# A change to a kernel

A Trainium2 kernel in raw Bass. Each change is traced through the code before it is run; then its result is given, and at the end why.

## The inputs

From the reference program:

~~~python
kernel_name = 'mk_xattn_seq_d4_seqx_r4_6c2546'
~~~

The reference program's inputs, by name, type and shape:

~~~text
x: float32 [16, 128, 256]
ctx_1024: float32 [16, 128, 256]
mask_BxS2_ik1: int32 [16, 128]
mask_1x1xSxS2_fk1: float32 [1, 1, 128, 128]
mask_Bx1x1xS2_fk0: float32 [16, 1, 1, 128]
mask_SxS_bk1: bool [128, 128]
L0_xattn_Wq: float32 [256, 256]
L0_xattn_Wk: float32 [256, 256]
L0_xattn_Wv: float32 [256, 256]
L0_xattn_Wo: float32 [256, 256]
L0_xattn_W1: float32 [256, 1024]
L0_xattn_b1: float32 [1024]
L0_xattn_W2: float32 [1024, 256]
L0_xattn_b2: float32 [256]
L0_xattn_ln1_g: float32 [256]
L0_xattn_ln1_b: float32 [256]
L0_xattn_ln2_g: float32 [256]
L0_xattn_ln2_b: float32 [256]
L1_xattn_ln1_g: float32 [256]
L1_xattn_ln1_b: float32 [256]
L1_xattn_ln2_g: float32 [256]
L1_xattn_ln2_b: float32 [256]
L1_xattn_ln3_g: float32 [256]
L1_xattn_ln3_b: float32 [256]
L1_xattn_a1_wq: float32 [256, 256]
L1_xattn_a1_wk: float32 [256, 256]
L1_xattn_a1_wv: float32 [256, 256]
L1_xattn_a1_wo: float32 [256, 256]
L1_xattn_a1_bo: float32 [256]
L1_xattn_a2_wq: float32 [256, 256]
L1_xattn_a2_wk: float32 [256, 256]
L1_xattn_a2_wv: float32 [256, 256]
L1_xattn_a2_wo: float32 [256, 256]
L1_xattn_a2_bo: float32 [256]
L1_xattn_ff_w1: float32 [256, 2048]
L1_xattn_ff_b1: float32 [2048]
L1_xattn_ff_w2: float32 [1024, 256]
L1_xattn_ff_b2: float32 [256]
L1_xattn_d_q1: float32 [1]
L1_xattn_d_k1: float32 [1]
L1_xattn_d_v1: float32 [1]
L1_xattn_d_w1: float32 [1]
L1_xattn_d_q2: float32 [1]
L1_xattn_d_k2: float32 [1]
L1_xattn_d_v2: float32 [1]
L1_xattn_d_w2: float32 [1]
L2_xattn_mha1_wq: float32 [256, 256]
L2_xattn_mha1_bq: float32 [256]
L2_xattn_mha1_wk: float32 [256, 256]
L2_xattn_mha1_bk: float32 [256]
L2_xattn_mha1_wv: float32 [256, 256]
L2_xattn_mha1_bv: float32 [256]
L2_xattn_mha1_wo: float32 [256, 256]
L2_xattn_mha1_bo: float32 [256]
L2_xattn_mha2_wq: float32 [256, 256]
L2_xattn_mha2_bq: float32 [256]
L2_xattn_mha2_wk: float32 [256, 256]
L2_xattn_mha2_bk: float32 [256]
L2_xattn_mha2_wv: float32 [256, 256]
L2_xattn_mha2_bv: float32 [256]
L2_xattn_mha2_wo: float32 [256, 256]
L2_xattn_mha2_bo: float32 [256]
L2_xattn_ffn_w1: float32 [256, 1024]
L2_xattn_ffn_b1: float32 [1024]
L2_xattn_ffn_w2: float32 [1024, 256]
L2_xattn_ffn_b2: float32 [256]
L2_xattn_ln1_g: float32 [256]
L2_xattn_ln1_b: float32 [256]
L2_xattn_ln2_g: float32 [256]
L2_xattn_ln2_b: float32 [256]
L2_xattn_ln3_g: float32 [256]
L2_xattn_ln3_b: float32 [256]
L3_xattn_ca_qw: float32 [256, 256]
L3_xattn_ca_qb: float32 [256]
L3_xattn_ca_kw: float32 [256, 256]
L3_xattn_ca_kb: float32 [256]
L3_xattn_ca_vw: float32 [256, 256]
L3_xattn_ca_vb: float32 [256]
L3_xattn_ca_ow: float32 [256, 256]
L3_xattn_ca_ob: float32 [256]
L3_xattn_sa_qw: float32 [256, 256]
L3_xattn_sa_qb: float32 [256]
L3_xattn_sa_kw: float32 [256, 256]
L3_xattn_sa_kb: float32 [256]
L3_xattn_sa_vw: float32 [256, 256]
L3_xattn_sa_vb: float32 [256]
L3_xattn_sa_ow: float32 [256, 256]
L3_xattn_sa_ob: float32 [256]
L3_xattn_w1: float32 [256, 1024]
L3_xattn_b1: float32 [1024]
L3_xattn_w2: float32 [1024, 256]
L3_xattn_b2: float32 [256]
L3_xattn_ln1_g: float32 [256]
L3_xattn_ln1_b: float32 [256]
L3_xattn_ln2_g: float32 [256]
L3_xattn_ln2_b: float32 [256]
L3_xattn_ln3_g: float32 [256]
L3_xattn_ln3_b: float32 [256]
~~~

## The kernel

This version passes the check below. Parts that the changes do not touch are left out, as marked.

~~~python
import concourse.bass as bass
from concourse import mybir
from contextlib import ExitStack
FP32 = mybir.dt.float32
BF16 = mybir.dt.bfloat16
ALU = mybir.AluOpType
ACT = mybir.ActivationFunctionType
AX = mybir.AxisListType
B, S, D, H, FF = 16, 128, 256, 16, 1024
DH = D // H
P = 128
C = D // P
G = 4
NG = B // G
T = G * S
FC = FF // P
HC = H // C
HALF = HC // 2
U = G * C
MAGIC = 12582912.0
STEPS = [
    [("ctx", {}), ("stage", {}), ("tin", {}), ("local", {}), ("out", {"w": "Wo"}),
     ("norm", {"eps": 1e-5}), ("post", {"g": "L0_ln1_g", "b": "L0_ln1_b"}), ("tin", {"g": "L0_ln1_g", "b": "L0_ln1_b"}),
     ("bias", {"v": "L0_b2"}), ("ffn", {"w1": "W1", "b1": "L0_b1", "w2": "W2", "act": "relu"}),
     ("norm", {"eps": 1e-5}), ("post", {"g": "L0_ln2_g", "b": "L0_ln2_b"})],
    [("ctx", {}),
     ("norm", {"eps": 1e-5}), ("tin", {"g": "L1_ln1_g", "b": "L1_ln1_b"}), ("bias", {"v": "L1_a1_bo"}),
     ("att", {"w": "a1_w%s", "src": "self", "quant": 0}), ("out", {"w": "a1_wo"}),
     ("norm", {"eps": 1e-5}), ("tin", {"g": "L1_ln2_g", "b": "L1_ln2_b"}), ("bias", {"v": "L1_a2_bo"}),
     ("att", {"w": "a2_w%s", "src": "ctx", "quant": 1}), ("out", {"w": "a2_wo"}),
     ("norm", {"eps": 1e-5}), ("tin", {"g": "L1_ln3_g", "b": "L1_ln3_b"}), ("bias", {"v": "L1_ff_b2"}),
     ("ffn", {"w1": "ff_w1", "b1": "L1_ff_b1", "w2": "ff_w2", "act": "geglu"})],
    [("ctx", {}), ("stage", {}), ("tin", {}), ("bias", {"v": "L2_mha1_bo"}),
     ("att", {"w": "mha1_w%s", "src": "self", "b": "L2_mha1_b%s", "mask": "look"}), ("out", {"w": "mha1_wo"}),
     ("norm", {"eps": 1e-6}), ("post", {"g": "L2_ln1_g", "b": "L2_ln1_b"}), ("tin", {"g": "L2_ln1_g", "b": "L2_ln1_b"}),
     ("bias", {"v": "L2_mha2_bo"}),
     ("att", {"w": "mha2_w%s", "src": "ctx", "b": "L2_mha2_b%s", "mask": "pad"}), ("out", {"w": "mha2_wo"}),
     ("norm", {"eps": 1e-6}), ("post", {"g": "L2_ln2_g", "b": "L2_ln2_b"}), ("tin", {"g": "L2_ln2_g", "b": "L2_ln2_b"}),
     ("bias", {"v": "L2_ffn_b2"}), ("ffn", {"w1": "ffn_w1", "b1": "L2_ffn_b1", "w2": "ffn_w2", "act": "relu"}),
     ("norm", {"eps": 1e-6}), ("post", {"g": "L2_ln3_g", "b": "L2_ln3_b"})],
    [("ctx", {}),
     ("norm", {"eps": 1e-5}), ("tin", {"g": "L3_ln1_g", "b": "L3_ln1_b"}), ("bias", {"v": "L3_ca_ob"}),
     ("att", {"w": "ca_%sw", "src": "ctx", "b": "L3_ca_%sb"}), ("out", {"w": "ca_ow"}),
     ("norm", {"eps": 1e-5}), ("tin", {"g": "L3_ln2_g", "b": "L3_ln2_b"}), ("bias", {"v": "L3_sa_ob"}),
     ("att", {"w": "sa_%sw", "src": "self", "b": "L3_sa_%sb", "mask": "drop"}), ("out", {"w": "sa_ow"}),
     ("norm", {"eps": 1e-5}), ("tin", {"g": "L3_ln3_g", "b": "L3_ln3_b"}), ("bias", {"v": "L3_b2"}),
     ("ffn", {"w1": "w1", "b1": "L3_b1", "w2": "w2", "act": "gelu"})],
]
NL = len(STEPS)
def events_of(kind, arg):
    ev = [kind]
    if kind in ("stage", "norm"):
        ev.append("xn")
    if kind in ("out", "ffn"):
        ev.append("yadd")
    if kind == "att" and "quant" in arg:
        ev.append("qatt")
    if kind == "att" and "mask" in arg:
        ev.append("matt")
    if kind == "ffn" and arg["act"] == "geglu":
        ev.append("geglu")
    return ev
KINDS = ["ctx", "stage", "norm", "xn", "tin", "bias", "local", "att", "qatt", "matt", "out", "ffn", "geglu", "yadd", "post"]
PER_PASS = {k: [sum(k in events_of(*s) for s in layer) for layer in STEPS] for k in KINDS}
BEFORE = {k: [NG * sum(PER_PASS[k][:n]) for n in range(NL + 1)] for k in KINDS}
def layer_weights():
    def dd(names, pre):
        return [(n, pre + n, D, D) for n in names]
    return [
        dd(["Wq", "Wk", "Wv", "Wo"], "L0_xattn_") + [("W1", "L0_xattn_W1", D, FF), ("W2", "L0_xattn_W2", FF, D)],
        dd(["a1_wq", "a1_wk", "a1_wv", "a1_wo", "a2_wq", "a2_wk", "a2_wv", "a2_wo"], "L1_xattn_")
        + [("ff_w1", "L1_xattn_ff_w1", D, 2 * FF), ("ff_w2", "L1_xattn_ff_w2", FF, D)],
        dd(["mha1_wq", "mha1_wk", "mha1_wv", "mha1_wo", "mha2_wq", "mha2_wk", "mha2_wv", "mha2_wo"], "L2_xattn_")
        + [("ffn_w1", "L2_xattn_ffn_w1", D, FF), ("ffn_w2", "L2_xattn_ffn_w2", FF, D)],
        dd(["ca_qw", "ca_kw", "ca_vw", "ca_ow", "sa_qw", "sa_kw", "sa_vw", "sa_ow"], "L3_xattn_")
        + [("w1", "L3_xattn_w1", D, FF), ("w2", "L3_xattn_w2", FF, D)],
    ]
WEIGHTS = layer_weights()
COLUMNS = [("L0_ln1_g", D), ("L0_ln1_b", D), ("L0_b1", FF)] \
    + [(f"L1_ln{n}_{v}", D) for n in (1, 2, 3) for v in "gb"] + [("L1_ff_b1", 2 * FF)] \
    + [(f"L2_mha{n}_b{v}", D) for n in (1, 2) for v in "qk"] + [(f"L2_ln{n}_{v}", D) for n in (1, 2) for v in "gb"] \
    + [("L2_ffn_b1", FF)] \
    + [(f"L3_{n}_{v}b", D) for n in ("ca", "sa") for v in "qk"] + [(f"L3_ln{n}_{v}", D) for n in (1, 2, 3) for v in "gb"] \
    + [("L3_b1", FF)]
ROWS = ["L0_ln1_g", "L0_ln1_b", "L0_b2", "L0_ln2_g", "L0_ln2_b", "L1_a1_bo", "L1_a2_bo", "L1_ff_b2",
        "L2_mha1_bo", "L2_mha1_bv", "L2_ln1_g", "L2_ln1_b", "L2_mha2_bo", "L2_mha2_bv", "L2_ln2_g", "L2_ln2_b",
        "L2_ffn_b2", "L2_ln3_g", "L2_ln3_b", "L3_ca_ob", "L3_ca_vb", "L3_sa_ob", "L3_sa_vb", "L3_b2"]
DELTAS = ["d_q1", "d_k1", "d_v1", "d_w1", "d_q2", "d_k2", "d_v2", "d_w2"]
def program(nc, a, out):
    ctx = ExitStack()
    with ctx:
        def sb(name, shape, dt=FP32):
            return ctx.enter_context(nc.sbuf_tensor(name, shape, dt))
        def sem(name):
            return ctx.enter_context(nc.semaphore(name))
        w_slot = [sb("w_slot0", [P, C * 4 * 2 * D + 2 * C * FF]), sb("w_slot1", [P, C * 8 * D + C * 2 * FF + FC * D])]
        x_all = sb("x_all", [P, B, D])
        xn = sb("xn", [P, G, D])
        ctx_in = sb("ctx_in", [P, G, D])
        hT = sb("hT", [P, C, T])
        cT = sb("cT", [P, C, T])
        QT = sb("QT", [P, C, T])
        KT = sb("KT", [P, C, T])
        V = sb("V", [P, G, H, DH + 1])
        O = sb("O", [P, G, D])
        QTb = sb("QTb", [P, C, T], BF16)
        KTb = sb("KTb", [P, C, T], BF16)
        Vb = sb("Vb", [P, G, D], BF16)
        work = sb("work", [P, 8192])
        ident = sb("ident", [P, P])
        ident_b = sb("ident_b", [P, P], BF16)
        own_head = sb("own_head", [P, HC])
        own_head_b = sb("own_head_b", [P, HC], BF16)
        vrows = sb("vrows", [P, P])
        vcols = sb("vcols", [P, P])
        vcols_q = sb("vcols_q", [P, P])
        rows = sb("rows", [P, len(ROWS), D])
        look = sb("look", [P, S])
        pad = sb("pad", [P, B, S])
        drop_in = sb("drop_in", [P, S], mybir.dt.uint8)
        drop = sb("drop", [P, S])
        seen = sb("seen", [P, S])
        live = sb("live", [P, 3])
        keep_in = sb("keep_in", [P, B], mybir.dt.int32)
        keep = sb("keep", [P, B])
        deltas = sb("deltas", [P, 8])
        rdeltas = sb("rdeltas", [P, 8])
        score_scale = sb("score_scale", [P, 2])
        out_scale = sb("out_scale", [P, 2])
        neg_half = sb("neg_half", [P, G])
        stats = sb("stats", [P, G, 6])
        meanvar = sb("meanvar", [P, G, 2])
        vareps = sb("vareps", [P, G])
        rstd = sb("rstd", [P, G])
        rowmax = sb("rowmax", [P, 2, H])
        rowsum = sb("rowsum", [P, 2, H])
        rowinv = sb("rowinv", [P, 2, H])
        oinv = sb("oinv", [P, 2, H])
        E = sb("E", [P, 2, D])
        UN = HC * S
        prob = [work[:, UN * n:UN * (n + 1)] for n in range(4)]
        KB = [work[:, UN * (4 + n):UN * (5 + n)] for n in range(2)]
        PT = [work[:, UN * (6 + n):UN * (7 + n)] for n in range(2)]
        KBb = [k[:, 0:UN // 2].bitcast(BF16) for k in KB]
        PTb = [p[:, 0:UN // 2].bitcast(BF16) for p in PT]
        probb = [p[:, UN // 2:UN].bitcast(BF16) for p in PT]
        hid = work[:, 0:FC * T].rearrange("p (c t) -> p c t", c=FC)
        gate = [work[:, FC * T + n * T:FC * T + (n + 1) * T] for n in range(2)]
        prod = [work[:, 2048 * n:2048 * (n + 1)] for n in range(4)]
        OT = sb("OT", [P, C, T])
        ps = ctx.enter_context(nc.psum_tensor("ps", [P, 8, 512], FP32))
        def bank(n, width=512):
            return ps[:, n, 0:width]
        names = """live_step waits_passed x_loaded ctx_loaded vrows_loaded rows_loaded small_loaded stored
            ident_zeroed ident_ready own_zeroed own_half own_ready consts_ready vcols_ps vcols_ready tables_ready
            ctx_ps ctx_ready xn_ready tin_ps hT_ready stats_ready moments_ready eps_added rstd_ready
            scaled_in post_done bias_done yadd_done y_ps
            q_ps k_ps v_ps q_ready k_ready v_ready quant_a quant_b KB_ready scores_ps masked max_ready shifted exp_ready
            sum_ready inv_ready weighted rounded prob_ready PT_ps PT_ready o_ps oinv_ready o_ready ot_ps ot_ready
# ... lines 160 to 162 left out
        s = {n: sem(n) for n in names}
        w_att = [sem(f"w_att{n}") for n in range(NL)]
        w_ffn = [sem(f"w_ffn{n}") for n in range(NL)]
        def use(kind, layer, g, k):
            n = PER_PASS[kind][layer]
            return g * n + (BEFORE[kind][layer] + k)
        weight = []
        for layer in range(NL):
            at, table = 0, {}
            for name, arg, k, n in WEIGHTS[layer]:
# ... lines 173 to 181 left out
        def col(name, c, table=vcols):
            return table[:, col_at[name][0] + c:col_at[name][0] + c + 1]
        def row(name):
            return rows[:, ROWS.index(name), :]
        def src_of(name):
            return a[name[0:3] + "xattn_" + name[3:]]
        def numbered(layer):
            n = {k: 0 for k in KINDS}
            for kind, arg in STEPS[layer]:
                yield kind, arg, dict(n)
                for e in events_of(kind, arg):
                    n[e] += 1
        def x_of(g, j):
            return x_all[:, bass.ds(g * G + j, 1), :]
        def wait_apart(eng, signal, value):
            eng.wait_ge(signal, value)
            eng.sem_inc(s["waits_passed"], 1)
        N_SMALL = 4 + len(DELTAS)
        block = ctx.enter_context(nc.Block())
        @block.sync
        def _(sp):
# ... lines 203 to 205 left out
            def load_weights(layer):
                for name, arg, k, n in WEIGHTS[layer]:
                    done = w_att[layer] if n == D and k == D else w_ffn[layer]
                    sp.dma_start(weight[layer][name], a[arg].rearrange("(c p) n -> p c n", p=P)).then_inc(done, 16)
            def load_ctx_at(t, g):
                sp.wait_ge(s["ctx_ps"], t * C)
                sp.dma_start(ctx_in[:, :, :], ctx_view[:, bass.ds(g * G, G), :]).then_inc(s["ctx_loaded"], 16)
# ... lines 213 to 227 left out
            load_weights(1)
            with sp.Fori(1, NG) as g:
                load_ctx_at(g, g)
                sp.wait_ge(s["xn_ready"], G * (use("xn", 0, g, 0) - PER_PASS["xn"][0] + 1))
                sp.dma_start(x_all[:, bass.ds(g * G, G), :], x_view[:, bass.ds(g * G, G), :]).then_inc(s["x_loaded"], 16)
            load_ctx_at(NG, 0)
            for layer in range(1, NL):
                with sp.Fori(1, NG - 1) as g:
                    load_ctx_at(g + layer * NG, g)
                if layer + 1 < NL:
                    sp.wait_ge(s["yadd_done"], G * BEFORE["yadd"][layer])
                    load_weights(layer + 1)
                load_ctx_at(NG - 1 + layer * NG, NG - 1)
                if layer + 1 < NL:
                    load_ctx_at((layer + 1) * NG, 0)
            with sp.Fori(0, NG) as g:
                sp.wait_ge(s["yadd_done"], G * use("yadd", NL - 1, g, PER_PASS["yadd"][NL - 1]))
                sp.dma_start(out_view[:, bass.ds(g * G, G), :], x_all[:, bass.ds(g * G, G), :]).then_inc(s["stored"], 16)
            sp.wait_ge(s["stored"], 16 * NG)
        @block.tensor
        def _(pe):
            def product(dst, lhsT, rhs, chunks):
                for c in range(chunks):
                    mm = pe.matmul(dst, lhsT(c), rhs(c), start=(c == 0), stop=(c == chunks - 1))
                return mm
            def tok(j):
                return slice(j * S, (j + 1) * S)
            def ctx_step(layer, g):
                pe.wait_ge(s["ctx_loaded"], 16 * (use("ctx", layer, g, 0) + 1))
                for c in range(C):
                    for j in range(G):
                        mm = pe.transpose(bank(2 + c)[:, tok(j)], ctx_in[:, j, c * P:(c + 1) * P], ident[:, :])
                    mm.then_inc(s["ctx_ps"], 1)
            def tin_step(layer, g, n):
                pe.wait_ge(s["xn_ready"], G * use("xn", layer, g, n["xn"]))
                for c in range(C):
                    for j in range(G):
                        mm = pe.transpose(bank(c)[:, tok(j)], xn[:, j, c * P:(c + 1) * P], ident[:, :])
                    mm.then_inc(s["tin_ps"], 1)
            def local_step(layer, g, n):
                w = weight[layer]
                pe.wait_ge(s["hT_ready"], C * use("tin", layer, g, n["tin"]))
                pe.wait_ge(s["ctx_ready"], C * (use("ctx", layer, g, 0) + 1))
                for j in range(G):
                    product(bank(2 * j)[:, 0:D], lambda c: hT[:, c, tok(j)], lambda c: w["Wq"][:, c, :], C)
                    product(bank(2 * j)[:, D:2 * D], lambda c: cT[:, c, tok(j)], lambda c: w["Wk"][:, c, :], C)
                    product(bank(2 * j + 1)[:, 0:D], lambda c: cT[:, c, tok(j)], lambda c: w["Wv"][:, c, :], C)\
                        .then_inc(s["loc_ps"], 1)
# ... lines 276 to 293 left out
                def scores(u):
                    j, c = u // C, u % C
                    if u == 0:
                        pe.wait_ge(s["q_ready"], C * (att + 1))
                        pe.wait_ge(s["k_ready"], C * (att + 1))
                    pe.wait_ge(s["KB_ready"], U * att + u + 1)
                    if u >= C:
                        pe.wait_ge(s["shifted"], U * att + u - C + 1)
                    for half in range(2):
                        mm = pe.matmul(bank(2 * c + half), q_at[:, c, tok(j)],
                                       k_at[u % 2][:, half * 512:(half + 1) * 512], start=True, stop=True)
                    mm.then_inc(s["scores_ps"], 1)
# ... lines 306 to 312 left out
                    for half in range(2):
                        if u >= 1:
                            pe.wait_ge(s["PT_ready"], 2 * (U * att + u - 1) + half + 1)
                        for h in range(HALF):
                            cols = slice((half * HALF + h) * S, (half * HALF + h + 1) * S)
                            if quant:
                                mm = pe.transpose(bank(4 + half).bitcast(BF16)[:, h * S:(h + 1) * S], probb[u % 2][:, cols], eye[:, :])
                            else:
                                mm = pe.transpose(bank(4 + half)[:, h * S:(h + 1) * S], prob[u % 4][:, cols], eye[:, :])
                        mm.then_inc(s["PT_ps"], 1)
                def values(u):
                    j, c = u // C, u % C
                    pe.wait_ge(s["PT_ready"], 2 * (U * att + u + 1))
                    if j >= 2 and c == 0:
                        pe.wait_ge(s["o_ready"], G * (use("out", layer, g, n["out"])) + j - 1)
                    for h in range(HC):
                        hh = c * HC + h
                        rhs = Vb[:, j, hh * DH:(hh + 1) * DH] if quant else V[:, j, hh, :]
                        lhsT = (PTb if quant else PT)[u % 2][:, h * S:(h + 1) * S]
                        mm = pe.matmul(bank(6 + j % 2)[:, hh * width:(hh + 1) * width], lhsT, rhs, start=True, stop=True)
                    mm.then_inc(s["o_ps"], 1)
                lag = 3 if quant else 2
                for i in range(U + lag + 1):
                    if i < U:
                        scores(i)
                    if 0 <= i - lag < U:
                        turn(i - lag)
                    if 0 <= i - lag - 1 < U:
                        values(i - lag - 1)
            def out_step(layer, g, n, arg):
                k = use("out", layer, g, n["out"])
                y = use("yadd", layer, g, n["yadd"])
                pe.wait_ge(s["o_ready"], G * (k + 1))
                for j in range(G):
                    for c in range(C):
                        mm = pe.transpose(bank(j)[:, c * P:(c + 1) * P], O[:, j, c * P:(c + 1) * P], ident[:, :])
                    mm.then_inc(s["ot_ps"], 1)
                for j in range(G):
                    pe.wait_ge(s["ot_ready"], G * k + j + 1)
                    product(bank(4 + j)[:, 0:D], lambda c: OT[:, c, tok(j)], lambda c: weight[layer][arg["w"]][:, c, :], C)\
                        .then_inc(s["y_ps"], 1)
            def ffn_step(layer, g, n, arg):
                w1, w2 = weight[layer][arg["w1"]], weight[layer][arg["w2"]]
                k = use("ffn", layer, g, n["ffn"])
                pe.wait_ge(s["hT_ready"], C * use("tin", layer, g, n["tin"]))
                for f in range(FC):
                    if arg["act"] == "geglu":
                        if f >= 2:
                            pe.wait_ge(s["hid_ready"], FC * k + f - 1)
                        product(bank(2 * (f % 2) + 1), lambda c: w1[:, c, FF + f * P:FF + (f + 1) * P], lambda c: hT[:, c, :], C)\
                            .then_inc(s["gate_ps"], 1)
                        product(bank(2 * (f % 2)), lambda c: w1[:, c, f * P:(f + 1) * P], lambda c: hT[:, c, :], C)\
                            .then_inc(s["hid_ps"], 1)
                    else:
                        if f >= 4:
                            pe.wait_ge(s["hid_ready"], FC * k + f - 3)
                        product(bank(f % 4), lambda c: w1[:, c, f * P:(f + 1) * P], lambda c: hT[:, c, :], C)\
                            .then_inc(s["hid_ps"], 1)
                pe.wait_ge(s["hid_ready"], FC * (k + 1))
                for j in range(G):
                    product(bank(4 + j)[:, 0:D], lambda f: hid[:, f, tok(j)], lambda f: w2[:, f, :], FC).then_inc(s["y_ps"], 1)
            pe.wait_ge(s["ident_ready"], 2)
            pe.wait_ge(s["vrows_loaded"], 16 * len(COLUMNS))
            pe.transpose(bank(0)[:, 0:n_cols], vrows[0:n_cols, :], ident[0:n_cols, 0:n_cols]).then_inc(s["vcols_ps"], 1)
            pe.wait_ge(s["tables_ready"], 1)
            for layer in range(NL):
                n_att = sum(1 for w in WEIGHTS[layer] if w[2] == D and w[3] == D)
                pe.wait_ge(w_att[layer], 16 * n_att)
                pe.wait_ge(w_ffn[layer], 16 * (len(WEIGHTS[layer]) - n_att))
                with pe.Fori(0, NG) as g:
                    for kind, arg, n in numbered(layer):
                        if kind == "ctx":
                            ctx_step(layer, g)
                        elif kind == "tin":
                            tin_step(layer, g, n)
                        elif kind == "local":
                            local_step(layer, g, n)
                        elif kind == "att":
                            att_step(layer, g, n, arg)
                        elif kind == "out":
                            out_step(layer, g, n, arg)
                        elif kind == "ffn":
                            ffn_step(layer, g, n, arg)
        @block.scalar
        def _(act):
            def tok(j):
                return slice(j * S, (j + 1) * S)
            def ctx_step(layer, g):
                k = use("ctx", layer, g, 0)
                for c in range(C):
                    act.wait_ge(s["ctx_ps"], C * k + c + 1)
                    act.activation(cT[:, c, :], bank(2 + c), ACT.Copy).then_inc(s["ctx_ready"], 1)
            def stage_step(layer, g, n):
                act.wait_ge(s["x_loaded"], 16 * (g + 1) if layer == 0 else 16 * NG)
                act.wait_ge(s["yadd_done"], G * use("yadd", layer, g, 0))
                act.wait_ge(s["post_done"], G * use("post", layer, g, 0))
                act.activation(xn[:, :, :], x_all[:, bass.ds(g * G, G), :], ACT.Copy).then_inc(s["xn_ready"], G)
            def tin_step(layer, g, n, arg):
                k = use("tin", layer, g, n["tin"])
                for c in range(C):
                    act.wait_ge(s["tin_ps"], C * k + c + 1)
                    if arg:
                        act.activation(hT[:, c, :], bank(c), ACT.Identity, bias=col(arg["b"], c), scale=col(arg["g"], c))\
                            .then_inc(s["hT_ready"], 1)
                    else:
                        act.activation(hT[:, c, :], bank(c), ACT.Copy).then_inc(s["hT_ready"], 1)
            def local_step(layer, g, n):
                k = use("local", layer, g, 0)
                for j in range(G):
                    act.wait_ge(s["loc_ps"], G * k + j + 1)
                    act.activation(KT[:, j // 2, (j % 2) * D:(j % 2 + 1) * D], bank(2 * j)[:, D:2 * D], ACT.Copy,
                                   scale=keep[:, bass.ds(g * G + j, 1)]).then_inc(s["locK_ready"], 1)
                    act.activation(QT[:, j // 2, (j % 2) * D:(j % 2 + 1) * D], bank(2 * j)[:, 0:D], ACT.Copy)\
                        .then_inc(s["locQ_ready"], 1)
                    act.activation(V.rearrange("p g h d -> p (g h d)")[:, j * D:(j + 1) * D], bank(2 * j + 1)[:, 0:D], ACT.Copy)\
                        .then_inc(s["locV_ready"], 1)
                for j in range(G):
                    act.wait_ge(s["E_shift"], G * k + j + 1)
                    act.activation(E[:, j % 2, :], E[:, j % 2, :], ACT.Exp).then_inc(s["E_exp"], 1)
            def att_step(layer, g, n, arg):
                quant = "quant" in arg
                att = use("att", layer, g, n["att"])
                if not quant:
                    scale = float(DH) ** -0.5
                    for c in range(C):
                        act.wait_ge(s["q_ps"], C * att + c + 1)
                        act.activation(QT[:, c, :], bank(c), ACT.Identity, bias=col(arg["b"] % "q", c, vcols_q), scale=scale)\
                            .then_inc(s["q_ready"], 1)
                    for c in range(C):
                        act.wait_ge(s["k_ps"], C * att + c + 1)
                        act.activation(KT[:, c, :], bank(2 + c), ACT.Identity, bias=col(arg["b"] % "k", c))\
                            .then_inc(s["k_ready"], 1)
                def exps(u):
                    act.wait_ge(s["shifted"], U * att + u + 1)
                    scale = score_scale[:, arg["quant"]:arg["quant"] + 1] if quant else 1.0
                    act.activation(prob[u % 4], prob[u % 4], ACT.Exp, scale=scale).then_inc(s["exp_ready"], 1)
                def integers(u):
                    qatt = use("qatt", layer, g, n["qatt"])
                    act.wait_ge(s["rounded"], U * qatt + u + 1)
                    if u >= 2:
                        act.wait_ge(s["PT_ps"], 2 * (U * att + u - 1))
                    act.activation(probb[u % 2], prob[u % 4], ACT.Copy, bias=-MAGIC).then_inc(s["prob_ready"], 1)
                def copies(u):
                    if u >= 2:
                        act.wait_ge(s["o_ps"], U * att + u - 1)
                    for half in range(2):
                        act.wait_ge(s["PT_ps"], 2 * (U * att + u) + half + 1)
                        if quant:
                            act.activation(PTb[u % 2][:, half * 512:(half + 1) * 512], bank(4 + half).bitcast(BF16)[:, 0:512], ACT.Copy)\
                                .then_inc(s["PT_ready"], 1)
                        else:
                            act.activation(PT[u % 2][:, half * 512:(half + 1) * 512], bank(4 + half), ACT.Copy)\
                                .then_inc(s["PT_ready"], 1)
                for i in range(U + 3):
                    if i < U:
                        exps(i)
                    if quant and 0 <= i - 2 < U:
                        integers(i - 2)
                    if 0 <= i - (3 if quant else 2) < U:
                        copies(i - (3 if quant else 2))
            def out_step(layer, g, n):
                k = use("out", layer, g, n["out"])
                for j in range(G):
                    act.wait_ge(s["ot_ps"], G * k + j + 1)
                    act.activation(OT[:, :, tok(j)], bank(j)[:, 0:D].rearrange("p (c t) -> p c t", c=C), ACT.Copy)\
                        .then_inc(s["ot_ready"], 1)
            def ffn_step(layer, g, n, arg):
                k = use("ffn", layer, g, n["ffn"])
                if arg["act"] == "geglu":
                    kg = use("geglu", layer, g, 0)
                    for f in range(FC):
                        act.wait_ge(s["gate_ps"], FC * kg + f + 1)
                        if f >= 2:
                            act.wait_ge(s["hid_ready"], FC * k + f - 1)
                        act.activation(gate[f % 2], bank(2 * (f % 2) + 1), ACT.Gelu, bias=col(arg["b1"], FC + f))\
                            .then_inc(s["gate_ready"], 1)
                    return
                func = ACT.Relu if arg["act"] == "relu" else ACT.Gelu
                for f in range(FC):
                    act.wait_ge(s["hid_ps"], FC * k + f + 1)
                    act.activation(hid[:, f, :], bank(f % 4), func, bias=col(arg["b1"], f)).then_inc(s["hid_ready"], 1)
            act.wait_ge(s["tables_ready"], 1)
            for layer in range(NL):
                with act.Fori(0, NG) as g:
                    for kind, arg, n in numbered(layer):
                        if kind == "ctx":
                            ctx_step(layer, g)
                        elif kind == "stage":
                            stage_step(layer, g, n)
# ... lines 502 to 512 left out
        def _(dve):
            def norm_step(layer, g, n):
                k = use("norm", layer, g, n["norm"])
                dve.wait_ge(s["yadd_done"], G * use("yadd", layer, g, n["yadd"]))
                wait_apart(dve, s["post_done"], G * use("post", layer, g, n["post"]))
                for j in range(G):
                    dve.bn_stats(stats[:, j, :], x_of(g, j)).then_inc(s["stats_ready"], 1)
# ... lines 520 to 526 left out
            def yadd_step(layer, g, n):
                y = use("yadd", layer, g, n["yadd"])
                for j in range(G):
                    dve.wait_ge(s["y_ps"], G * y + j + 1)
                    if n["bias"]:
                        dve.wait_ge(s["bias_done"], G * use("bias", layer, g, n["bias"]) - G + j + 1)
                    else:
                        dve.wait_ge(s["xn_ready"], G * use("xn", layer, g, n["xn"]))
                    dve.tensor_tensor(x_of(g, j), bank(4 + j)[:, 0:D].unsqueeze(1), x_of(g, j), ALU.add).then_inc(s["yadd_done"], 1)
            def local_step(layer, g, n):
                k = use("local", layer, g, 0)
# ... lines 538 to 557 left out
                def weights_of(j):
                    e = E[:, j % 2, :].rearrange("p (x y) -> p x y", x=DH)
                    dve.wait_ge(s["E_exp"], G * k + j + 1)
                    dve.tensor_reduce(rowsum[:, 0, :], e, AX.X, ALU.add).then_inc(s["E_sum"], 1)
                    dve.wait_ge(s["E_sum"], G * k + j + 1)
                    dve.reciprocal(rowinv[:, 0, :], rowsum[:, 0, :]).then_inc(s["E_inv"], 1)
                    dve.wait_ge(s["E_inv"], G * k + j + 1)
                    dve.tensor_tensor(e, e, rowinv[:, 0, :].unsqueeze(2).broadcast_to([P, DH, DH]), ALU.mult)\
                        .then_inc(s["E_ready"], 1)
                def mixes(j):
                    for half in range(2):
                        dve.wait_ge(s["prodB"], 2 * (G * k + j) + half + 1)
                        dve.tensor_reduce(O[:, j, half * P:(half + 1) * P], prod[2 + half].rearrange("p (e y) -> p e y", y=DH),
                                          AX.X, ALU.add).then_inc(s["o_ready" if half else "locO_part"], 1)
# ... lines 572 to 578 left out
            def att_step(layer, g, n, arg):
# ... lines 580 to 583 left out
                def quantise(dst, scratch, src, delta, at, done):
                    dve.tensor_scalar(scratch, src, rdeltas[:, delta:delta + 1], -128.0, ALU.mult, ALU.max).then_inc(s["quant_a"], 1)
                    dve.wait_ge(s["quant_a"], at + 1)
                    dve.tensor_scalar(scratch, scratch, 127.0, MAGIC, ALU.min, ALU.add).then_inc(s["quant_b"], 1)
                    dve.wait_ge(s["quant_b"], at + 1)
                    dve.tensor_scalar(dst, scratch, MAGIC, None, ALU.subtract).then_inc(done, 1)
# ... lines 590 to 629 left out
                def sums(u):
                    dw = 4 * arg["quant"] + 3
                    pr = prob[u % 4].rearrange("p (h k) -> p h k", h=HC)
                    dve.wait_ge(s["exp_ready"], U * att + u + 1)
                    dve.tensor_reduce(rowsum[:, u % 2, 0:HC], pr, AX.X, ALU.add).then_inc(s["sum_ready"], 1)
                    dve.wait_ge(s["sum_ready"], U * qatt + u + 1)
                    dve.reciprocal(rowinv[:, u % 2, 0:HC], rowsum[:, u % 2, 0:HC]).then_inc(s["inv_ready"], 1)
                    dve.wait_ge(s["inv_ready"], 2 * (U * qatt + u) + 1)
                    if u >= 2:
                        dve.wait_ge(s["weighted"], U * qatt + u - 1)
                    dve.tensor_scalar(oinv[:, u % 2, 0:HC], rowinv[:, u % 2, 0:HC], rdeltas[:, dw:dw + 1], None, ALU.mult)\
                        .then_inc(s["inv_ready"], 1)
                def round_weights(u):
                    dve.wait_ge(s["weighted"], U * qatt + u + 1)
                    dve.tensor_scalar(prob[u % 4], prob[u % 4], 255.0, MAGIC, ALU.min, ALU.add).then_inc(s["rounded"], 1)
                def outputs(j):
                    dve.wait_ge(s["o_ps"], U * att + C * (j + 1))
                    if quant:
                        dve.tensor_scalar(O[:, j, :], bank(6 + j % 2)[:, 0:D], out_scale[:, arg["quant"]:arg["quant"] + 1], None, ALU.mult)\
                            .then_inc(s["o_ready"], 1)
                        return
                    o = bank(6 + j % 2)[:, 0:H * (DH + 1)].rearrange("p (h d) -> p h d", h=H)
                    nth = G * (att - BEFORE["att"][2]) + j + 1
                    dve.reciprocal(oinv[:, j % 2, :].unsqueeze(2), o[:, :, DH:DH + 1]).then_inc(s["oinv_ready"], 1)
                    dve.wait_ge(s["oinv_ready"], nth)
                    if masked and arg["mask"] == "drop":
                        dve.scalar_tensor_tensor(out=O[:, j, :].rearrange("p (h d) -> p h d", h=H), in0=o[:, :, 0:DH],
                                                 scalar=live[:, 2:3], in1=oinv[:, j % 2, :].unsqueeze(2).broadcast_to([P, H, DH]),
                                                 op0=ALU.mult, op1=ALU.mult).then_inc(s["o_ready"], 1)
                        return
                    dve.tensor_tensor(O[:, j, :].rearrange("p (h d) -> p h d", h=H), o[:, :, 0:DH],
                                      oinv[:, j % 2, :].unsqueeze(2).broadcast_to([P, H, DH]), ALU.mult).then_inc(s["o_ready"], 1)
                late = 5 if quant else 4
                for i in range(U + late):
                    if i < U:
                        shift(i)
                    if quant and 0 <= i - 1 < U:
                        sums(i - 1)
                    if quant and 0 <= i - 2 < U:
                        round_weights(i - 2)
                    u = i - late + 1
                    if u >= 0 and u % C == C - 1:
                        outputs(u // C)
            def ffn_step(layer, g, n, arg):
                k = use("ffn", layer, g, n["ffn"])
                if arg["act"] != "geglu":
                    return
                kg = use("geglu", layer, g, 0)
                for f in range(FC):
                    dve.wait_ge(s["hid_ps"], FC * k + f + 1)
                    dve.wait_ge(s["gate_ready"], FC * kg + f + 1)
                    dve.scalar_tensor_tensor(out=hid[:, f, :], in0=bank(2 * (f % 2)), scalar=col(arg["b1"], f), in1=gate[f % 2],
                                             op0=ALU.add, op1=ALU.mult).then_inc(s["hid_ready"], 1)
            dve.wait_ge(s["consts_ready"], 1)
            dve.wait_ge(s["small_loaded"], 16 * N_SMALL)
            dve.tensor_scalar(keep[:, :], keep_in[:, :], 0.0, 2.0 / DH, ALU.not_equal, ALU.mult)
            dve.tensor_scalar(look[:, :], look[:, :], -1e9, None, ALU.mult)
            dve.tensor_scalar(pad[:, :, :], pad[:, :, :], -1e9, None, ALU.mult)
            dve.tensor_scalar(drop[:, :], drop_in[:, :], -3e38, None, ALU.mult)
            dve.tensor_scalar(seen[:, :], drop_in[:, :], 0.0, None, ALU.is_equal).then_inc(s["live_step"], 1)
            dve.wait_ge(s["live_step"], 1)
            dve.tensor_reduce(live[:, 0:1], seen[:, :], AX.X, ALU.max).then_inc(s["live_step"], 1)
            dve.wait_ge(s["live_step"], 2)
            dve.reciprocal(live[:, 1:2], live[:, 0:1]).then_inc(s["live_step"], 1)
            dve.wait_ge(s["live_step"], 3)
            dve.tensor_tensor(live[:, 2:3], live[:, 0:1], live[:, 1:2], ALU.mult)
            dve.reciprocal(rdeltas[:, :], deltas[:, :])
            for n in range(2):
                dve.tensor_scalar(score_scale[:, n:n + 1], deltas[:, 4 * n:4 * n + 1], deltas[:, 4 * n + 1:4 * n + 2], float(DH) ** -0.5,
                                  ALU.mult, ALU.mult)
                dve.tensor_tensor(out_scale[:, n:n + 1], deltas[:, 4 * n + 2:4 * n + 3], deltas[:, 4 * n + 3:4 * n + 4], ALU.mult)
            dve.wait_ge(s["vcols_ps"], 1)
            dve.tensor_copy(vcols[:, 0:n_cols], bank(0)[:, 0:n_cols])
            dve.tensor_scalar(vcols_q[:, 0:n_cols], bank(0)[:, 0:n_cols], float(DH) ** -0.5, None, ALU.mult)\
                .then_inc(s["tables_ready"], 1)
            dve.wait_ge(s["tables_ready"], 1)
            for layer in range(NL):
                if layer == 1:
                    dve.wait_ge(s["rows_loaded"], 16 * len(ROWS))
                if layer == 2:
                    dve.wait_ge(s["consts_ready"], 2)
                with dve.Fori(0, NG) as g:
                    for kind, arg, n in numbered(layer):
                        if kind == "norm":
                            norm_step(layer, g, n)
                        elif kind == "local":
                            local_step(layer, g, n)
                        elif kind == "att":
                            att_step(layer, g, n, arg)
                        elif kind == "out":
                            yadd_step(layer, g, n)
                        elif kind == "ffn":
                            ffn_step(layer, g, n, arg)
                            yadd_step(layer, g, n)
        @block.gpsimd
        def _(pool):
            def norm_step(layer, g, n, arg):
                k = use("norm", layer, g, n["norm"])
                wait_apart(pool, s["moments_ready"], G * (k + 1))
                pool.tensor_scalar(vareps[:, :], meanvar[:, :, 1], arg["eps"], None, ALU.add).then_inc(s["eps_added"], 1)
                pool.wait_ge(s["eps_added"], k + 1)
                pool.tensor_tensor(rstd[:, :], vareps[:, :], neg_half[:, :], ALU.pow).then_inc(s["rstd_ready"], 1)
            def post_step(layer, g, n, arg):
                k = use("post", layer, g, n["post"])
                for j in range(G):
                    wait_apart(pool, s["xn_ready"], G * use("xn", layer, g, n["xn"]) - G + j + 1)
                    pool.tensor_tensor(x_of(g, j), xn[:, j, :].unsqueeze(1), row(arg["g"]).unsqueeze(1), ALU.mult).then_inc(s["scaled_in"], 1)
                for j in range(G):
                    wait_apart(pool, s["scaled_in"], G * k + j + 1)
                    pool.tensor_tensor(x_of(g, j), x_of(g, j), row(arg["b"]).unsqueeze(1), ALU.add).then_inc(s["post_done"], 1)
            def bias_step(layer, g, n, arg):
                for j in range(G):
                    pool.wait_ge(s["xn_ready"], G * use("xn", layer, g, n["xn"]) - G + j + 1)
                    wait_apart(pool, s["post_done"], G * use("post", layer, g, n["post"]) - G + j + 1 if n["post"] else
                               G * use("post", layer, g, 0))
                    pool.tensor_tensor(x_of(g, j), x_of(g, j), row(arg["v"]).unsqueeze(1), ALU.add).then_inc(s["bias_done"], 1)
            def local_step(layer, g, n):
                k = use("local", layer, g, 0)
                def energies(j):
                    q = QT[:, j // 2, (j % 2) * D:(j % 2 + 1) * D].rearrange("p (h d) -> p d h", h=H)[:, 0:DH // 2, :].unsqueeze(2)\
                        .broadcast_to([P, DH // 2, DH, H])
                    kk = KT[:, j // 2, (j % 2) * D:(j % 2 + 1) * D].rearrange("p (h d) -> p d h", h=H).unsqueeze(1)\
                        .broadcast_to([P, DH // 2, DH, H])
                    pool.wait_ge(s["locK_ready"], G * k + j + 1)
                    pool.wait_ge(s["locQ_ready"], G * k + j + 1)
                    if j >= 1:
                        pool.wait_ge(s["E_part"], 2 * (G * k + j))
                    pool.tensor_tensor(prod[0].rearrange("p (x y h) -> p x y h", x=DH // 2, y=DH), q, kk, ALU.mult)\
                        .then_inc(s["prodA_pool"], 1)
                def mixes(j):
                    pool.wait_ge(s["E_ready"], G * k + j + 1)
                    pool.wait_ge(s["locV_ready"], G * k + j + 1)
                    v = V.rearrange("p g h d -> p (g h d)")[:, j * D:(j + 1) * D].rearrange("p (h d) -> p h d", h=H).unsqueeze(1)\
                        .broadcast_to([P, DH // 2, H, DH])
                    for half in range(2):
                        e = E[:, j % 2, half * P:(half + 1) * P].rearrange("p (x y) -> p x y", y=DH).unsqueeze(2)\
                            .broadcast_to([P, DH // 2, H, DH])
                        if j >= 1:
                            pool.wait_ge(s["o_ready" if half else "locO_part"], G * k + j)
                        pool.tensor_tensor(prod[2 + half].rearrange("p (x h y) -> p x h y", x=DH // 2, h=H), e, v, ALU.mult)\
                            .then_inc(s["prodB"], 1)
                energies(0)
                for j in range(G):
                    if j + 1 < G:
                        energies(j + 1)
                    mixes(j)
            def att_step(layer, g, n, arg):
                quant = "quant" in arg
                att = use("att", layer, g, n["att"])
                own = own_head_b if quant else own_head
                def spread(u):
                    j, c = u // C, u % C
                    if u == 0:
                        pool.wait_ge(s["k_ready"], C * (att + 1))
                    if u >= 2:
                        pool.wait_ge(s["scores_ps"], U * att + u - 1)
                    keys = (KTb if quant else KT)[:, c, j * S:(j + 1) * S].unsqueeze(1).broadcast_to([P, HC, S])
                    dst = (KBb if quant else KB)[u % 2].rearrange("p (h k) -> p h k", h=HC)
                    pool.tensor_tensor(dst, keys, own[:, :].unsqueeze(2).broadcast_to([P, HC, S]), ALU.mult).then_inc(s["KB_ready"], 1)
                def weigh(u):
                    qatt = use("qatt", layer, g, n["qatt"])
                    pr = prob[u % 4].rearrange("p (h k) -> p h k", h=HC)
                    pool.wait_ge(s["inv_ready"], 2 * (U * qatt + u + 1))
                    pool.tensor_tensor(pr, pr, oinv[:, u % 2, 0:HC].unsqueeze(2).broadcast_to([P, HC, S]), ALU.mult)\
                        .then_inc(s["weighted"], 1)
                for i in range(U + 2):
                    if i < U:
                        spread(i)
                    if quant and 0 <= i - 2 < U:
                        weigh(i - 2)
            pool.memset(ident[:, :], 0.0).then_inc(s["ident_zeroed"], 1)
            pool.memset(ident_b[:, :], 0.0).then_inc(s["ident_zeroed"], 1)
            pool.memset(own_head[:, :], 1.0).then_inc(s["own_zeroed"], 1)
            pool.wait_ge(s["ident_zeroed"], 2)
            for m in (ident, ident_b):
                pool.affine_select(out=m[:, :], in_=m[:, :], compare_op=ALU.not_equal, fill=1.0, base=0, pattern=[[-1, P]],
                                   channel_multiplier=1).then_inc(s["ident_ready"], 1)
            pool.wait_ge(s["own_zeroed"], 1)
            pool.affine_select(out=own_head[:, :], in_=own_head[:, :], compare_op=ALU.is_ge, fill=0.0, base=0,
                               pattern=[[-DH, HC]], channel_multiplier=1).then_inc(s["own_half"], 1)
            pool.wait_ge(s["own_half"], 1)
            pool.affine_select(out=own_head[:, :], in_=own_head[:, :], compare_op=ALU.is_ge, fill=0.0, base=DH - 1,
                               pattern=[[DH, HC]], channel_multiplier=-1).then_inc(s["own_ready"], 1)
            pool.wait_ge(s["own_ready"], 1)
            pool.tensor_copy(own_head_b[:, :], own_head[:, :])
            pool.memset(neg_half[:, :], -0.5)
            pool.memset(V[:, :, :, :], 1.0).then_inc(s["consts_ready"], 1)
            pool.wait_ge(s["consts_ready"], 1)
            pool.wait_ge(s["rows_loaded"], 16 * len(ROWS))
            for layer in range(NL):
                if layer == 2:
                    pool.wait_ge(s["yadd_done"], G * BEFORE["yadd"][2])
                    pool.memset(V[:, :, :, :], 1.0).then_inc(s["consts_ready"], 1)
                with pool.Fori(0, NG) as g:
                    for kind, arg, n in numbered(layer):
                        if kind == "norm":
                            norm_step(layer, g, n, arg)
                        elif kind == "post":
                            post_step(layer, g, n, arg)
                        elif kind == "bias":
                            bias_step(layer, g, n, arg)
                        elif kind == "local":
                            local_step(layer, g, n)
                        elif kind == "att":
                            att_step(layer, g, n, arg)
INS = ["x", "ctx_1024", "mask_BxS2_ik1", "mask_1x1xSxS2_fk1", "mask_Bx1x1xS2_fk0", "mask_SxS_bk1"] \
    + [w[1] for layer in WEIGHTS for w in layer] \
    + sorted({n[0:3] + "xattn_" + n[3:] for n in [c[0] for c in COLUMNS] + ROWS}) + ["L1_xattn_" + d for d in DELTAS]
def kernel(**inputs):
    import numpy as np
    import concourse.bacc as bacc
    from concourse.bass_utils import run_bass_kernel_spmd
    nc = bacc.Bacc("TRN2", target_bir_lowering=False, num_devices=1)
    arrays, args = {}, {}
    for name in INS:
        v = inputs[name]
        if name == "mask_BxS2_ik1":
            v = v.T
        v = np.ascontiguousarray(v)
        if v.dtype == np.bool_:
            v = v.view(np.uint8)
        arrays[f"in_{name}"] = v
        args[name] = nc.dram_tensor(f"in_{name}", v.shape, mybir.dt.from_np(v.dtype), kind="ExternalInput").ap()
    out = nc.dram_tensor("out", (B, S, D), FP32, kind="ExternalOutput").ap()
    program(nc, args, out)
    r = run_bass_kernel_spmd(nc, [arrays], core_ids=[0])
    return r.results[0]["out"]
~~~

## The check

Each version is built for the chip and then run in the instruction-level simulator with its race detector on. The run must end, and the outputs must be finite and agree with the reference within bounds. A version can fail by a data race, a semaphore race, a deadlock, NaN or inf, wrong values, a read of memory that it has not written, or a refusal by the build. The simulator fills memory that was never written with NaN and refuses most reads of bytes that still belong to an earlier tile. The race detector takes semaphore waits and drains, with what follows from them, as order. Queue order serves between TensorE's matmuls and transposes, except in the row-tile case below; on another engine it does not order a compute instruction's write after an earlier compute instruction's read, whatever the distance. It also counts as data races, when nothing orders them, two engines on one PSUM bank and 32-partition quadrant, reads included; two matmuls from different row tiles of one tiling mode into one bank and quadrant; and two Pool instructions in which different Q7 cores both read or both write the same 16 partitions, the cores being counted from each operand's start partition. A wait on an engine's compute instruction covers its earlier compute instructions. Most reads of SBUF or PSUM bytes last written under another tensor's name are refused, padding included.

## Change 1, to the kernel above

~~~diff
--- before.py
+++ after.py
@@ -62,7 +62,7 @@
     return ev
 KINDS = ["ctx", "stage", "norm", "xn", "tin", "bias", "local", "att", "qatt", "matt", "out", "ffn", "geglu", "yadd", "post"]
 PER_PASS = {k: [sum(k in events_of(*s) for s in layer) for layer in STEPS] for k in KINDS}
-BEFORE = {k: [NG * sum(PER_PASS[k][:n]) for n in range(NL + 1)] for k in KINDS}
+BEFORE = {k: [(k == "post") + NG * sum(PER_PASS[k][:n]) for n in range(NL + 1)] for k in KINDS}
 def layer_weights():
     def dd(names, pre):
         return [(n, pre + n, D, D) for n in names]
@@ -404,7 +404,8 @@
                     act.activation(cT[:, c, :], bank(2 + c), ACT.Copy).then_inc(s["ctx_ready"], 1)
             def stage_step(layer, g, n):
                 act.wait_ge(s["x_loaded"], 16 * (g + 1) if layer == 0 else 16 * NG)
-                act.wait_ge(s["yadd_done"], G * use("yadd", layer, g, 0))
+                if layer > 0:
+                    act.wait_ge(s["yadd_done"], G * use("yadd", layer, g, 0))
                 act.wait_ge(s["post_done"], G * use("post", layer, g, 0))
                 act.activation(xn[:, :, :], x_all[:, bass.ds(g * G, G), :], ACT.Copy).then_inc(s["xn_ready"], G)
             def tin_step(layer, g, n, arg):
@@ -812,7 +813,7 @@
                                pattern=[[DH, HC]], channel_multiplier=-1).then_inc(s["own_ready"], 1)
             pool.wait_ge(s["own_ready"], 1)
             pool.tensor_copy(own_head_b[:, :], own_head[:, :])
-            pool.memset(neg_half[:, :], -0.5)
+            pool.memset(neg_half[:, :], -0.5).then_inc(s["post_done"], G)
             pool.memset(V[:, :, :, :], 1.0).then_inc(s["consts_ready"], 1)
             pool.wait_ge(s["consts_ready"], 1)
             pool.wait_ge(s["rows_loaded"], 16 * len(ROWS))
~~~

### Trace

1. The diff, hunk by hunk.
   - Hunk 1: `BEFORE["post"][n]` grows by 1 for every n, since `(k == "post")` is True for that key. All `use("post", ...)` values rise by 1. Other kinds keep their values.
   - Hunk 2: `stage_step` on ACT drops its `yadd_done` wait in layer 0 only. The buffers there are `x_all` and `xn`.
   - Hunk 3: the Pool memset of `neg_half` now adds G = 4 to `post_done`.

2. Hunk 3 first, since it feeds the waits. The memset adds 4; Pool then runs `memset(V...)` and waits `consts_ready` at 1, and such a wait covers the engine's earlier instructions. So `post_done` is 4 before Pool enters the layer loops. Every printed increment of `post_done` is Pool's. An increment of G on a compute instruction already occurs on `xn_ready`. `neg_half` itself is unchanged.

3. Values of `use("post")` in layer 0, with PER_PASS 2: g*2 + 1 + k. Stage at g=0 waits 4, at g=1 waits 12, at g=3 waits 28. `post_done` would be 4 after the memset, 8 after the first post of g=0, 12 after the second, and 28 after g=2. The waits on `post_done` itself are consistent. Norm on DVE at g=0 first waits 4, also consistent. The bias step with n["post"]=1 waits 4*2 - 4 + j + 1 = 5+j, which the j-th add of the first post would give.

4. Does the lost `yadd_done` wait leave `x_all` or `xn` open? At g=0 its value was 0, so nothing is lost. At g=1 it was 8, and the `post_done` wait of 12 asks for all of g=0's second post. That post waits on `xn_ready` of the second norm, whose `bn_stats` follow `yadd_done`. The chain gives the same order for `x_all`. The printed lines of `norm_step` leave out the write of `xn`, but the post adds follow its `xn_ready`. In layers 1 to 3 the wait remains. This suspicion closes.

5. Which other lines use `use("post")`? `post_step` does: `k = use("post", layer, g, n["post"])`. That k is then used in `wait_apart(pool, s["scaled_in"], G * k + j + 1)`, on a semaphore other than `post_done`. Does `scaled_in` get the same head start?

6. First post, layer 0, g=0, n["post"]=0: k = 0 + 1 + 0 = 1. The first loop issues four multiplies, j = 0..3, each with `.then_inc(s["scaled_in"], 1)`, so `scaled_in` goes 0 to 4. The second loop at j=0 waits for 4*1 + 0 + 1 = 5. Before the change it waited for 1, and at j=3 for 4.

7. Could something else lift `scaled_in` to 5? The only printed increment is in that first loop, and the memset raises `post_done` only. Parts of `norm_step`, `local_step` and `att_step` are left out. The former wait values equal the count of multiplies exactly (1..4 for the first post, 5..8 for the second), so another source would have let these waits pass before their multiplies. The next multiply comes from the second `post_step`, later on the same Pool stream, behind the blocked wait. Pool therefore stops at 4 against 5.

8. What the others do then. The first post's adds never issue, so `post_done` stays at 4. Pool never reaches bias, so `bias_done` stays at 0. PE can transpose `xn` and run the ffn, as these need `xn_ready` and `hT_ready`. DVE's `yadd_step` after the ffn waits `bias_done` at 4*1 - 4 + 0 + 1 = 1 and stops. ACT at g=1 waits `post_done` at 12 and stops. SP waits for progress in later passes. All streams are held for ever.

9. Does an earlier fault exist? Before the stop at g=0, every changed wait is either 4 on `post_done`, met by the memset, or the removed wait of 0. The first norm's `pow` reads `neg_half` after the same `consts_ready` wait. No new operand or memory is involved. The four multiplies keep their `xn_ready` waits and write `x_all` after the norm has read it, as the unchanged chain has it.

10. Weighing: the shift in `BEFORE["post"]` is matched on `post_done` but not on `scaled_in`, whose wait takes its number from the same k. The stop is certain on every schedule and comes in the first pass of layer 0. The lost `yadd_done` wait is harmless. The forecast is a hang, with Pool waiting for `scaled_in` at 5 while it holds 4.

Verdict before the run: it deadlocks (chance of passing: 2 in 100).

### Result

The version deadlocked.

~~~text
DeadlockException: Deadlock detected!
simulate(): machine quiescent with 22 timeline(s) still parked — deadlock:
  Core 0: PL waits for an instruction of its own.
  The program has branches, so an instruction said to be still to come may never run.
  Core 0: PL is stuck at I-6450 (EventSemaphore, just before kernel.py:740): scaled_in (Sem126) is 4 and must be >= 5. PL I-64
~~~

## Trying a fix

Trace step 6 found this fault: the parked PL wait, `scaled_in` is 4 and must be >= 5, is its j=0 wait with k = 1. The message is cut after "PL I-64". The repair must take the head start G out of that wait alone; `post_done` matches.

~~~diff
--- before.py
+++ after.py
@@ -737,5 +737,5 @@
                     pool.tensor_tensor(x_of(g, j), xn[:, j, :].unsqueeze(1), row(arg["g"]).unsqueeze(1), ALU.mult).then_inc(s["scaled_in"], 1)
                 for j in range(G):
-                    wait_apart(pool, s["scaled_in"], G * k + j + 1)
+                    wait_apart(pool, s["scaled_in"], G * k - G + j + 1)
                     pool.tensor_tensor(x_of(g, j), x_of(g, j), row(arg["b"]).unsqueeze(1), ALU.add).then_inc(s["post_done"], 1)
             def bias_step(layer, g, n, arg):
~~~

The first post waits for `scaled_in` at 1 to 4 again and the second at 5 to 8, so each wait matches its multiply. The `post_done` waits keep their offset, met by the `neg_half` memset. The dropped `yadd_done` wait is first exercised at g=1, where `post_done` at 12 already follows the last yadd of g=0. The remaining risk is a left-out line that uses `use("post", ...)` for another semaphore; a pass is expected. Chance of passing: 93 in 100.

The patched version passed the check.

The run confirms that correcting the `scaled_in` wait is enough, with the `post_done` offset and the dropped `yadd_done` wait kept; the patched version was not run on a chip. The patch cures the fault and adds no order. "must take the head start G out of that wait alone" is too strict: an equal rise of `scaled_in` before the layer loops would also balance the count. The printed lines show no other wait that takes a count from `use("post", ...)` to a semaphore other than `post_done`.

## Why change 1 failed

The deciding rule comes from the code and the message: a wait must be reachable from increments that do not stand behind it. On one in-order stream, an offset that lifts the awaited count above all the increments that do not stand behind the wait needs a head start on that same semaphore that covers the difference. A chip would be expected to hang too (not run). The Trainium skill's page on debugging hangs names unsatisfiable semaphore waits as a usual cause. In the passing kernel k began at 0, which matched `scaled_in`.

The trace in hindsight. The forecast was right, and by the real cause. Step 6 decided it, and its count holds. The values of step 3 hold as well.

Step 7 leaned in part on left-out lines when it excluded another source of `scaled_in`; the value in the message settles that. Step 4 did not see the write of `xn` in `norm_step`. Its finding that the dropped `yadd_done` wait is harmless agrees with the patched version, which keeps that removal and passes. Step 8's account of the other engines is likely, since the message as printed names only PL.

To carry over. When a base count is shifted and one semaphore is given a matching head start, list every wait computed from that count. Check the first value of each one that lands on a different semaphore, as `scaled_in` did here.
